# Later slots for the second-layernorm and routing stages, and the activation transpose into PSUM split into two halves

A Trainium2 kernel in raw Bass, reviewed for correctness before it was run.

## The reference

~~~python
import numpy as np
import jax
import jax.numpy as jnp
def _softmax(x, axis=-1):
    return jax.nn.softmax(x, axis=axis)
def _gelu(x):
    return jax.nn.gelu(x, approximate=True)
def _silu(x):
    return jax.nn.silu(x)
def _sigmoid(x):
    return jax.nn.sigmoid(x)
def _layernorm(x, axis=-1, eps=1e-05):
    m = jnp.mean(x, axis=axis, keepdims=True)
    v = jnp.var(x, axis=axis, keepdims=True)
    return (x - m) / jnp.sqrt(v + eps)
def _scatter_add(tgt, idx, src, axis=0):
    return tgt.at[idx].add(src)
def _segment_sum(src, seg, n):
    return jax.ops.segment_sum(src, seg, n)
kernel_name = 'mk_lm_tower_d1_tok_ids1024_r4_7cb979'
def setup_inputs(seed: int=0):
    np.random.seed(seed)
    _w = jnp.asarray
    def _rec_inputs():
        import jax
        import jax.numpy as jnp
        _rk = jax.random.key(seed)
        x = jax.random.randint(jax.random.fold_in(_rk, 1), (32, 128), 0, 200, jnp.int32)
        return x
    x = _rec_inputs()
    def _L0_tok_setup():
        import jax, jax.numpy as jnp
        import numpy as np
        NUM_LEVELS = 32
        SCALE = 0.15
        OPEN_TOKENS = jnp.array([40, 91, 123], dtype=jnp.int32)
        CLOSE_TOKENS = jnp.array([41, 93, 125], dtype=jnp.int32)
        def _compute_levels(token_ids, num_levels):
            is_open = (token_ids[..., None] == OPEN_TOKENS).any(-1)
            is_close = (token_ids[..., None] == CLOSE_TOKENS).any(-1)
            delta = is_open.astype(jnp.int32) - is_close.astype(jnp.int32)
            def step(lvl, d):
                lvl = jnp.clip(lvl + d, 0, num_levels - 1)
                return (lvl, lvl)
            init = jnp.zeros(token_ids.shape[0], dtype=jnp.int32)
            _, levels = jax.lax.scan(step, init, delta.T)
            return levels.T
        key = jax.random.key(seed)
        k1, k2 = jax.random.split(key)
        token_ids = jax.random.randint(k1, (8, 2048), 0, 200, dtype=jnp.int32)
        level_emb = jax.random.normal(k2, (NUM_LEVELS, 256), dtype=jnp.float32)
        return {'token_ids': token_ids, 'level_emb': level_emb}
    _L0_tok_all = _L0_tok_setup()
    _L0_tok_in = {k: v for k, v in _L0_tok_all.items() if k in ('level_emb',)}
    del _L0_tok_all
    def _L0_attn_setup():
        import jax, jax.numpy as jnp
        import numpy as np
        HIDDEN = 256
        STATE = 16
        BATCH = 4
        SEQ = 512
        LN_EPS = 1e-05
        def _selective_scan(x_ssm, dt, A, Bm, Cm):
            Bsz, L, D = x_ssm.shape
            N = A.shape[1]
            def step(h, inp):
                xt, dtt, bt, ct = inp
                dA = jnp.exp(A[None] * dtt[..., None])
                dB = dtt[..., None] * bt[:, None, :]
                h = dA * h + dB * xt[..., None]
                y = jnp.sum(h * ct[:, None, :], axis=-1)
                return (h, y)
            h0 = jnp.zeros((Bsz, D, N), x_ssm.dtype)
            xs = (jnp.swapaxes(x_ssm, 0, 1), jnp.swapaxes(dt, 0, 1), jnp.swapaxes(Bm, 0, 1), jnp.swapaxes(Cm, 0, 1))
            _, ys = jax.lax.scan(step, h0, xs)
            return jnp.swapaxes(ys, 0, 1)
        key = jax.random.key(seed)
        ks = jax.random.split(key, 16)
        D, N = (HIDDEN, STATE)
        s = 0.02
        return {'x': jax.random.normal(ks[0], (BATCH, SEQ, D), dtype=jnp.float32), 'w_in': jax.random.normal(ks[1], (2 * D, D), dtype=jnp.float32) * s, 'b_in': jnp.zeros((2 * D,), jnp.float32), 'w_dt': jax.random.normal(ks[2], (D, D), dtype=jnp.float32) * s, 'b_dt': jnp.zeros((D,), jnp.float32), 'A_log': jax.random.normal(ks[3], (D, N), dtype=jnp.float32), 'w_B': jax.random.normal(ks[4], (N, D), dtype=jnp.float32) * s, 'b_B': jnp.zeros((N,), jnp.float32), 'w_C': jax.random.normal(ks[5], (N, D), dtype=jnp.float32) * s, 'b_C': jnp.zeros((N,), jnp.float32), 'D': jnp.ones((D,), jnp.float32), 'w_out': jax.random.normal(ks[6], (D, D), dtype=jnp.float32) * s, 'b_out': jnp.zeros((D,), jnp.float32), 'gamma': jnp.ones((D,), jnp.float32), 'beta': jnp.zeros((D,), jnp.float32)}
    _L0_attn_all = _L0_attn_setup()
    _L0_attn_in = {k: v for k, v in _L0_attn_all.items() if k in ('w_in', 'b_in', 'w_dt', 'b_dt', 'A_log', 'w_B', 'b_B', 'w_C', 'b_C', 'D', 'w_out', 'b_out', 'gamma', 'beta')}
    del _L0_attn_all
    def _L0_ffn_setup():
        import jax, jax.numpy as jnp
        import numpy as np
        HID, FFN, E, K = (256, 1024, 8, 2)
        CAP_FACTOR = 1.25
        key = jax.random.key(seed)
        k1, k2, k3, k4 = jax.random.split(key, 4)
        B, T = (4, 512)
        x = jax.random.normal(k1, (B, T, HID), dtype=jnp.float32)
        router_w = jax.random.normal(k2, (E, HID), dtype=jnp.float32) * 0.02
        w1 = jax.random.normal(k3, (E, HID, FFN), dtype=jnp.float32) * 0.02
        w2 = jax.random.normal(k4, (E, FFN, HID), dtype=jnp.float32) * 0.02
        return {'x': x, 'router_w': router_w, 'w1': w1, 'w2': w2}
    _L0_ffn_all = _L0_ffn_setup()
    _L0_ffn_in = {k: v for k, v in _L0_ffn_all.items() if k in ('router_w', 'w1', 'w2')}
    del _L0_ffn_all
    return {'x': x, 'L0_tok_level_emb': _L0_tok_in['level_emb'], 'L0_attn_w_in': _L0_attn_in['w_in'], 'L0_attn_b_in': _L0_attn_in['b_in'], 'L0_attn_w_dt': _L0_attn_in['w_dt'], 'L0_attn_b_dt': _L0_attn_in['b_dt'], 'L0_attn_A_log': _L0_attn_in['A_log'], 'L0_attn_w_B': _L0_attn_in['w_B'], 'L0_attn_b_B': _L0_attn_in['b_B'], 'L0_attn_w_C': _L0_attn_in['w_C'], 'L0_attn_b_C': _L0_attn_in['b_C'], 'L0_attn_D': _L0_attn_in['D'], 'L0_attn_w_out': _L0_attn_in['w_out'], 'L0_attn_b_out': _L0_attn_in['b_out'], 'L0_attn_gamma': _L0_attn_in['gamma'], 'L0_attn_beta': _L0_attn_in['beta'], 'L0_ffn_router_w': _L0_ffn_in['router_w'], 'L0_ffn_w1': _L0_ffn_in['w1'], 'L0_ffn_w2': _L0_ffn_in['w2']}
def reference(x, L0_tok_level_emb, L0_attn_w_in, L0_attn_b_in, L0_attn_w_dt, L0_attn_b_dt, L0_attn_A_log, L0_attn_w_B, L0_attn_b_B, L0_attn_w_C, L0_attn_b_C, L0_attn_D, L0_attn_w_out, L0_attn_b_out, L0_attn_gamma, L0_attn_beta, L0_ffn_router_w, L0_ffn_w1, L0_ffn_w2):
    import jax
    import jax.numpy as jnp
    def _L0_tok_ref(token_ids, level_emb):
        import jax, jax.numpy as jnp
        import numpy as np
        NUM_LEVELS = 32
        SCALE = 0.15
        OPEN_TOKENS = jnp.array([40, 91, 123], dtype=jnp.int32)
        CLOSE_TOKENS = jnp.array([41, 93, 125], dtype=jnp.int32)
        def _compute_levels(token_ids, num_levels):
            is_open = (token_ids[..., None] == OPEN_TOKENS).any(-1)
            is_close = (token_ids[..., None] == CLOSE_TOKENS).any(-1)
            delta = is_open.astype(jnp.int32) - is_close.astype(jnp.int32)
            def step(lvl, d):
                lvl = jnp.clip(lvl + d, 0, num_levels - 1)
                return (lvl, lvl)
            init = jnp.zeros(token_ids.shape[0], dtype=jnp.int32)
            _, levels = jax.lax.scan(step, init, delta.T)
            return levels.T
        levels = _compute_levels(token_ids, NUM_LEVELS)
        hierarchy_pos = level_emb[levels]
        return hierarchy_pos * SCALE
    def _L0_attn_ref(x, w_in, b_in, w_dt, b_dt, A_log, w_B, b_B, w_C, b_C, D, w_out, b_out, gamma, beta):
        import jax, jax.numpy as jnp
        import numpy as np
        HIDDEN = 256
        STATE = 16
        BATCH = 4
        SEQ = 512
        LN_EPS = 1e-05
        def _selective_scan(x_ssm, dt, A, Bm, Cm):
            Bsz, L, D = x_ssm.shape
            N = A.shape[1]
            def step(h, inp):
                xt, dtt, bt, ct = inp
                dA = jnp.exp(A[None] * dtt[..., None])
                dB = dtt[..., None] * bt[:, None, :]
                h = dA * h + dB * xt[..., None]
                y = jnp.sum(h * ct[:, None, :], axis=-1)
                return (h, y)
            h0 = jnp.zeros((Bsz, D, N), x_ssm.dtype)
            xs = (jnp.swapaxes(x_ssm, 0, 1), jnp.swapaxes(dt, 0, 1), jnp.swapaxes(Bm, 0, 1), jnp.swapaxes(Cm, 0, 1))
            _, ys = jax.lax.scan(step, h0, xs)
            return jnp.swapaxes(ys, 0, 1)
        residual = x
        xz = x @ w_in.T + b_in
        x_ssm, z = jnp.split(xz, 2, axis=-1)
        z = jax.nn.silu(z)
        dt = jax.nn.softplus(x_ssm @ w_dt.T + b_dt)
        Bm = x_ssm @ w_B.T + b_B
        Cm = x_ssm @ w_C.T + b_C
        A = -jnp.exp(A_log)
        y = _selective_scan(x_ssm, dt, A, Bm, Cm)
        y = y + D[None, None, :] * x_ssm
        y = y * z
        y = y @ w_out.T + b_out
        pre = y + residual
        mu = jnp.mean(pre, axis=-1, keepdims=True)
        var = jnp.mean(jnp.square(pre - mu), axis=-1, keepdims=True)
        return (pre - mu) * jax.lax.rsqrt(var + LN_EPS) * gamma + beta
    def _L0_ffn_ref(x, router_w, w1, w2):
        import jax, jax.numpy as jnp
        import numpy as np
        HID, FFN, E, K = (256, 1024, 8, 2)
        CAP_FACTOR = 1.25
        B, T, H = x.shape
        N = B * T
        x_flat = x.reshape(N, H)
        C = max(1, int(CAP_FACTOR * N / E * K))
        logits = x_flat @ router_w.T
        probs = jax.nn.softmax(logits, axis=-1)
        top_v, top_i = jax.lax.top_k(probs, K)
        top_v = top_v / jnp.sum(top_v, axis=-1, keepdims=True)
        out = jnp.zeros_like(x_flat)
        for k in range(K):
            eid = top_i[:, k]
            gate = top_v[:, k]
            onehot = jax.nn.one_hot(eid, E, dtype=jnp.int32)
            pos = jnp.take_along_axis(jnp.cumsum(onehot, axis=0), eid[:, None], axis=1)[:, 0] - 1
            keep = pos < C
            slot = jnp.where(keep, eid * C + pos, E * C)
            buf = jnp.zeros((E * C + 1, H), dtype=x.dtype).at[slot].add(x_flat * keep[:, None].astype(x.dtype))
            expert_in = buf[:E * C].reshape(E, C, H)
            h = jax.nn.gelu(jnp.einsum('ech,ehf->ecf', expert_in, w1), approximate=False)
            y = jnp.einsum('ecf,efh->ech', h, w2)
            tok = y.reshape(E * C, H)[jnp.minimum(slot, E * C - 1)]
            out = out + tok * (gate * keep.astype(x.dtype))[:, None]
        return out.reshape(B, T, H)
    h = _L0_tok_ref(x, L0_tok_level_emb)
    h = h + _L0_attn_ref(_layernorm(h, axis=-1), L0_attn_w_in, L0_attn_b_in, L0_attn_w_dt, L0_attn_b_dt, L0_attn_A_log, L0_attn_w_B, L0_attn_b_B, L0_attn_w_C, L0_attn_b_C, L0_attn_D, L0_attn_w_out, L0_attn_b_out, L0_attn_gamma, L0_attn_beta)
    h = h + _L0_ffn_ref(_layernorm(h, axis=-1), L0_ffn_router_w, L0_ffn_w1, L0_ffn_w2)
    return h
_drawn_inputs = setup_inputs
def setup_inputs(seed=0):
    import zlib
    import numpy as np
    out = dict(_drawn_inputs(seed))
    spreads = {'L0_attn_b_in': (0.0, 0.792),
     'L0_attn_b_dt': (0.0, 0.8),
     'L0_attn_b_B': (0.0, 0.8),
     'L0_attn_b_C': (0.0, 0.8),
     'L0_attn_D': (1.0, 0.6),
     'L0_attn_b_out': (0.0, 0.8),
     'L0_attn_gamma': (1.0, 0.2),
     'L0_attn_beta': (0.0, 0.1)}
    factors = {'L0_attn_w_dt': 8.0, 'L0_attn_A_log': 8.0, 'L0_attn_w_B': 5.002, 'L0_attn_w_C': 8.0}
    for name, (base, spread) in spreads.items():
        noise = np.random.default_rng([zlib.crc32(name.encode()), seed]).standard_normal(out[name].shape)
        drawn = base * np.exp(spread * noise) if base else spread * noise
        out[name] = jnp.asarray(drawn.astype(out[name].dtype))
    for name, factor in factors.items():
        out[name] = (out[name] * factor).astype(out[name].dtype)
    return out
~~~

## The kernel before

This version passed the check below.

Parts that the change does not touch are left out, as marked.

~~~python
import concourse.bass as bass
from concourse import mybir
from contextlib import ExitStack
BATCH, SEQ = 32, 128
NTOK = BATCH * SEQ
LEVELS = 32
HID = 256
STATE = 16
FFN = 1024
EXPERTS = 8
TOPK = 2
CAP = max(1, int(1.25 * NTOK / EXPERTS * TOPK))
TOK_SCALE = 0.15
EPS = 1e-5
P = 128
GCH = P // STATE
GROUPS = HID // GCH
CHUNK = 512
NCHUNK = NTOK // CHUNK
TILES = CHUNK // P
COPIES = 3 * LEVELS
TT = 256
REGION = TOPK * CAP
DUMMY_ROW = EXPERTS * REGION
FTILES = (TOPK * NTOK + EXPERTS * (TT - 1)) // TT
NROWS = DUMMY_ROW + TT
XW = HID + EXPERTS + 1
INIT_PARTS = 9
DROP = 1.0e6
X_UP = 16.0
W_UP = 64.0
H_UP = 16.0
# ... lines 33 to 39 left out
def program(nc, x_tok, level_emb, w_inT, b_in, w_dtT, b_dt, a_log, w_BT, b_B, w_CT, b_C, d_skip,
            w_outT, b_out, gamma, beta, router_wT, w1, w2, out):
    f32, bf16, f16, i32 = mybir.dt.float32, mybir.dt.bfloat16, mybir.dt.float16, mybir.dt.int32
    ALU, ACT, AX = mybir.AluOpType, mybir.ActivationFunctionType, mybir.AxisListType
    ctx = ExitStack()
    with ctx:
        def sb(name, shape, dt=f32):
            return ctx.enter_context(nc.sbuf_tensor(name, shape, dt))
        def ps(name, shape, dt=f32):
            return ctx.enter_context(nc.psum_tensor(name, shape, dt))
        def sem(name):
            return ctx.enter_context(nc.semaphore(name))
        level_dram = nc.dram_tensor("level_scratch", [BATCH, SEQ], f32, kind="Internal").ap()
        rows_dram = nc.dram_tensor("dispatch_rows", [NROWS, XW], f32, kind="Internal").ap()
        WSEC = 2 * FFN
# ... lines 55 to 59 left out
        T_N = HID * STATE
# ... lines 61 to 74 left out
        TA, TB, TC, TZ, TDX, TRB, THB = 0, T_N, 2 * T_N, 2 * T_N + P, 2 * T_N + P + HID, 2 * T_N + P + 2 * HID, 2 * T_N + P + 3 * HID
        NTAB = 2 * T_N + P + 4 * HID
        SMALL = NTAB - TC
        table = part(0, NTAB, bf16)[0:COPIES, :]
        onehot = part(0, NTOK, bf16)[0:COPIES, :]
        HRING, ARING = 16, 4
# ... lines 81 to 85 left out
        PIECE = FFN // 2
        PIECES = 8
        stage = part(0, 2 * PIECE)
        FR = 3
# ... lines 90 to 139 left out
        NP = HID + 2 * STATE
# ... lines 141 to 157 left out
        NE = EXPERTS
# ... lines 159 to 177 left out
        FT = FTILES + 1
# ... lines 179 to 186 left out
            return stage[0:1, at:at + n]
        le = row(FT * NE).rearrange("p (i e) -> p i e", e=NE)
        le2 = row(FT * NE).rearrange("p (i e) -> p i e", e=NE)
        gt = row(NE * NT10).rearrange("p (e k) -> p e k", e=NE)
        cnt, n8, nt, ntc = row(2 * NE), row(NE), row(NE), row(NE)
        ex, bel, rw1, rw2 = row(FT), row(FT), row(FT), row(FT)
        tile_expert = sb("tile_expert", [1, FT], i32)
        tile_row = sb("tile_row", [1, FT], i32)
        tgate = [part(1, 2) for k in range(FR)]
        gate = [part(1, 2) for k in range(FR)]
        tok_i = [part(1, 2, i32) for k in range(FR)]
        bank = [ps(f"bank{k}", [P, CHUNK]) for k in range(4)]
        misc = ps("misc", [P, CHUNK])
        xbank, bbank = bank[0:2], bank[2:4] + [misc]
        ybank = ps("ybank", [P, CHUNK])
        pre = ps("pre", [P, TILES * HID])
        logit_ps = pre[:, 0:TILES * NE].rearrange("p (j e) -> p j e", e=NE)
        cnt_ps = pre[:, 64:192].rearrange("p (k f) -> p k f", k=2)
        xTp16 = misc[:, :].bitcast(f16).rearrange("p (l c t) -> p l c t", l=2, c=2)
        yb = [ybank, pre[:, 0:CHUNK], pre[:, CHUNK:2 * CHUNK]]
        ld_tok, ld_emb, ld_w, ld_p, ld_a, ld_d, ld_g = [sem(f"ld_{k}") for k in ("tok", "emb", "w", "p", "a", "d", "g")]
        consts = sem("consts")
        consts2 = sem("consts2")
        rows_init = sem("rows_init")
        vstep = sem("vstep")
        lev_out, lev_back = sem("lev_out"), sem("lev_back")
        p_var, p_std, p_x0, p_x0T, p_x0Ts, p_xz, p_xzs, p_xsT, p_xsTs, p_dbc, p_abs, p_exp = [
            sem(f"p_{k}") for k in ("var", "std", "x0", "x0T", "x0Ts", "xz", "xzs", "xsT", "xsTs", "dbc", "abs", "exp")]
        p_zc, p_ez, p_eA, p_arg, p_v, p_hi, p_r, p_mid, p_tab, p_hot = [
            sem(f"p_{k}") for k in ("zc", "ez", "eA", "arg", "v", "hi", "r", "mid", "tab", "hot")]
        x_ready, x_copied, b_ready, scan_done = sem("x_ready"), sem("x_copied"), sem("b_ready"), sem("scan_done")
        mul_v, mul_p, sum_done, v_done = sem("mul_v"), sem("mul_p"), sem("sum_done"), sem("v_done")
        pre_ready, hb_ready, var1, std1, t1_ready, h_ready = [
            sem(k) for k in ("pre_ready", "hb_ready", "var1", "std1", "t1_ready", "h_ready")]
        var2, std2, nrm2, x2_ready, hi_ready, xT_ready, xT_copied, logit_ready = [
            sem(k) for k in ("var2", "std2", "nrm2", "x2_ready", "hi_ready", "xT_ready", "xT_copied", "logit_ready")]
        hot_ready, cnt_ready, cnt_taken, route_done, scattered, h_stored = [
            sem(k) for k in ("hot_ready", "cnt_ready", "cnt_taken", "route_done", "scattered", "h_stored")]
        w_loaded = [sem("w_loaded0"), sem("w_loaded1")]
        w_hi, w_lo = sem("w_hi"), sem("w_lo")
        tiles_ready, scan_phase_over = sem("tiles_ready"), sem("scan_phase_over")
        f_in = [sem(f"f_in{k}") for k in range(FR)]
        f_tp, f_xT, f_h, f_g, f_hi, f_lo, f_y, f_tg, f_gate, f_meta, f_ys, f_out = [
            sem(f"f_{k}") for k in ("tp", "xT", "h", "g", "hi", "lo", "y", "tg", "gate", "meta", "ys", "out")]
        XPER = GROUPS + 4
        def xpos(q):
            return q if q < 4 else (q + 2 if q < 18 else q + 3)
        C_POS, Z_POS = 4, (20, 35)
        VEC_MULS = [q for q in range(GROUPS) if q % 4 == 3]
        POOL_MULS = [q for q in range(GROUPS) if q not in VEC_MULS]
        def muls_before(group_list, q):
            return sum(1 for k in group_list if k < q)
        S_GATE, S_STATS1, S_GAMMA, S_H = (21, 5), (10, 11, 12, 12), 13, 16
        S_STATS2, S_NORM2, S_LOW, S_CHOOSE, S_PLACE = 18, 21, 26, 29, 36
        A_STD1, A_STD2, A_NORM2, A_HIGH, A_TURNED = 15, 22, 23, 25, (27, 29)
        T_PROJECT, T_BASE, T_TURN, T_LOGITS, T_COUNT = (7, 9, 10, 11), 15, 26, (28, 30), 35
        P_SEND = 11
        T_SUM = 8
        def piece_slot(k):
            return 2 + 3 * k
        def wait(eng, s, n):
            if not isinstance(n, int) or n > 0:
                eng.wait_ge(s, n)
        def chunks(eng, body):
            body(0, True, False, False)
            body(1, True, True, False)
            with eng.Fori(2, NCHUNK) as c:
                body(c, True, True, True)
            body(NCHUNK, False, True, True)
            body(NCHUNK + 1, False, False, True)
        def ahead(m, u, k):
            return FR * (m + (u + k) // FR) + (u + k) % FR, (u + k) % FR, m + (u + k) // FR
        block = ctx.enter_context(nc.Block())
        @block.sync
        def _(sp_):
            dma = sp_.dma_start
            dma(x_int, x_tok).then_inc(ld_tok, 16)
            for k in range(3):
                dma(emb[k * LEVELS:(k + 1) * LEVELS, :], level_emb).then_inc(ld_emb, 16)
            dma(pro_w, w_inT.rearrange("(c p) n -> p c n", p=P)).then_inc(ld_w, 16)
            dma(bin_b, b_in.partition_broadcast(COPIES)).then_inc(ld_w, 16)
            dma(pro_p[:, :, 0:HID], w_dtT.rearrange("(c p) n -> p c n", p=P)).then_inc(ld_p, 16)
            dma(pro_p[:, :, HID:HID + STATE], w_BT.rearrange("(c p) n -> p c n", p=P)).then_inc(ld_p, 16)
            dma(pro_p[:, :, HID + STATE:NP], w_CT.rearrange("(c p) n -> p c n", p=P)).then_inc(ld_p, 16)
            dma(bp_b[:, 0:HID], b_dt.partition_broadcast(COPIES)).then_inc(ld_p, 16)
            dma(bp_b[:, HID:HID + STATE], b_B.partition_broadcast(COPIES)).then_inc(ld_p, 16)
            dma(bp_b[:, HID + STATE:NP], b_C.partition_broadcast(COPIES)).then_inc(ld_p, 16)
            dma(expA, a_log.rearrange("d n -> (d n)").partition_broadcast(COPIES)).then_inc(ld_a, 16)
            sp_.wait_ge(p_hot, 1)
            dma(level_dram, lev_c).then_inc(lev_out, 16)
            sp_.wait_ge(lev_out, 16)
            dma(lev_all, level_dram.rearrange("b t -> (b t)").partition_broadcast(COPIES)).then_inc(lev_back, 16)
            dma(d_b, d_skip.partition_broadcast(COPIES)).then_inc(ld_d, 16)
            dma(bo_b, b_out.partition_broadcast(COPIES)).then_inc(ld_d, 16)
            dma(be_b, beta.partition_broadcast(COPIES)).then_inc(ld_d, 16)
            dma(gamma_b[:, :], gamma.partition_broadcast(P)).then_inc(ld_g, 16)
            dma(wo[:, :, :], w_outT.rearrange("(c p) n -> p c n", p=P)).then_inc(ld_g, 16)
            dma(rw[:, :, :], router_wT.rearrange("(c p) n -> p c n", p=P)).then_inc(ld_g, 16)
            sp_.wait_ge(consts2, 1)
            blk = NROWS // TT // INIT_PARTS
            for k in range(INIT_PARTS):
                view = rows_dram[k * blk * TT:(k + 1) * blk * TT, :].rearrange("(t s p) w -> s p t w", p=P, s=2)
                for s in range(2):
                    dma(view[s], init_row[:, s:s + 1, :].to_broadcast([P, blk, XW])).then_inc(rows_init, 16)
            dma(out[NTOK:NTOK + TT, :].rearrange("(s p) n -> p s n", p=P), init_row[:, :, 0:HID]).then_inc(rows_init, 16)
            def load_piece(c, k):
                wait(sp_, w_lo, PIECES * c + k - 1)
                dst = stage[:, (k % 2) * PIECE:(k % 2 + 1) * PIECE]
                if k < 4:
# ... lines 296 to 303 left out
            def body(c, main, prev, prev2):
                for q in range(GROUPS):
                    if prev:
                        for k in range(PIECES):
                            if q == max(piece_slot(k - 2), 0):
                                load_piece(c - 1, k)
                        if q == S_H + 1:
                            store_h(c - 1)
            chunks(sp_, body)
# ... lines 313 to 418 left out
        def _(act):
            A = nc.scalar.activation
# ... lines 421 to 428 left out
            def split(k, v, hi):
                act.wait_ge(p_v, k + 1)
                A(hi, v, ACT.Copy).then_inc(p_hi, 1)
                act.wait_ge(p_r, k + 1)
                A(hi, v, ACT.Copy).then_inc(p_mid, 1)
            split(0, small, small_h)
            act.wait_ge(p_arg, 1)
            A(tab_v, tab_v, ACT.Exp, scale=-1.0).then_inc(p_v, 1)
            split(1, tab_v, tab_h)
            split(2, tab_v, tab_h)
            def copy_decay(c, q):
                act.wait_ge(x_ready, XPER * c + xpos(q) + 1)
                wait(act, scan_done, GROUPS * c + q - (ARING - 1))
                dst = aslot(q).rearrange("p (b t) -> p b t", t=SEQ)[:, :, 1:]
                src = xbank[xpos(q) % 2][:, :].rearrange("p (b t) -> p b t", t=SEQ)[:, :, 1:]
                A(dst, src, ACT.Copy).then_inc(x_copied, 1)
            def copy_c(c):
                wait(act, mul_v, len(VEC_MULS) * c)
                wait(act, mul_p, len(POOL_MULS) * c)
                for k in range(2):
                    act.wait_ge(x_ready, XPER * c + C_POS + k + 1)
                    A(c_sb[:, k * TT:(k + 1) * TT], xbank[(C_POS + k) % 2][:, 0:TT], ACT.Copy).then_inc(x_copied, 1)
            def copy_z(c, half):
                act.wait_ge(x_ready, XPER * c + Z_POS[half] + 1)
                wait(act, v_done, 2 * c + half - 1)
                A(z_sb, xbank[Z_POS[half] % 2][:, :], ACT.Copy).then_inc(x_copied, 1)
            def weight_hi(c, k):
                if isinstance(c, int) and c == NCHUNK - 1 and k == 0:
                    act.wait_ge(sum_done, 8 * NCHUNK)
                act.wait_ge(w_loaded[k % 2], 16 * (PIECES // 2 * c + k // 2 + 1))
                which, at = (W1H, k * PIECE) if k < 4 else (W2H, (k - 4) * PIECE)
                A(wsec(c, which, at, PIECE), stage[:, (k % 2) * PIECE:(k % 2 + 1) * PIECE], ACT.Copy, scale=W_UP).then_inc(w_hi, 1)
            def end_op(cp, q):
                if q == A_STD1:
                    act.wait_ge(var1, cp + 1)
                    A(nrm[:, 1, :], nrm[:, 0, :], ACT.Sqrt).then_inc(std1, 1)
                if q == A_STD2:
                    act.wait_ge(var2, cp + 1)
                    A(nrm[:, 1, :], nrm[:, 0, :], ACT.Sqrt).then_inc(std2, 1)
                if q == A_NORM2:
                    act.wait_ge(nrm2, cp + 1)
                    act.wait_ge(h_stored, 16 * (cp + 1))
                if q in (A_NORM2, A_NORM2 + 1):
                    for j in range(2 * (q - A_NORM2), 2 * (q - A_NORM2) + 2):
                        A(rows4[:, j, :], rows4[:, j, :], ACT.Identity, bias=nrm[:, 3, j:j + 1],
                          scale=nrm[:, 2, j:j + 1]).then_inc(x2_ready, 1)
                if q == A_HIGH:
                    act.wait_ge(x2_ready, TILES * cp + TILES)
                    wait(act, scattered, 16 * 2 * TILES * cp)
                    A(x_hi, rows4[:, :, :], ACT.Copy, scale=X_UP).then_inc(hi_ready, 1)
                for k in range(2):
                    if q == A_TURNED[k]:
                        act.wait_ge(xT_ready, cp + 1)
                        wait(act, logit_ready, 2 * cp + k)
                        A(x2T, pre[:, k * CHUNK:(k + 1) * CHUNK].rearrange("p (j c t) -> p j c t", j=2, c=2),
                          ACT.Copy).then_inc(xT_copied, 1)
            def body(c, main, prev, prev2):
                for q in range(GROUPS):
                    if main:
                        copy_decay(c, q)
                        if q == 3:
                            copy_c(c)
                        if q == 17:
                            copy_z(c, 0)
                        if q == 31:
                            copy_z(c, 1)
                    if prev:
                        for k in range(PIECES):
                            if q == piece_slot(k):
                                weight_hi(c - 1, k)
                        end_op(c - 1, q)
            chunks(act, body)
            act.drain().then_inc(scan_phase_over, 1)
            act.wait_ge(scan_phase_over, 4)
            def take_x(i, s, m):
                act.wait_ge(f_in[s], 16 * (m + 1))
                e = act.value_load(tile_expert[0:1, bass.ds(i, 1)], min_val=0, max_val=NE - 1)
                wait(act, f_gate, i - FR + 1)
                A(tgate[s][:, :].unsqueeze(2), x_in[s][:, :, bass.ds(HID + e, 1)], ACT.Tanh, scale=0.5).then_inc(f_tg, 1)
                act.wait_ge(f_tp, i + 1)
                wait(act, f_h, 4 * (i - FR + 1))
                A(x_T[s], xTp16, ACT.Copy).then_inc(f_xT, 1)
            def activate(i, s):
                for b in range(4):
                    act.wait_ge(f_h, 4 * i + b + 1)
                    wait(act, f_lo, 4 * (i - 1) + b + 1)
                    A(g_sb[b], bank[b][:, :], ACT.Gelu, scale=1.0 / (X_UP * W_UP)).then_inc(f_g, 1)
                    act.wait_ge(f_g, 4 * i + b + 1)
                    if b == 0:
                        wait(act, f_y, i - FR + 1)
                    A(h_hi[s][:, 2 * b:2 * b + 2, :], g_sb[b].rearrange("p (j t) -> p j t", j=2), ACT.Copy,
                      scale=H_UP).then_inc(f_hi, 1)
            act.wait_ge(tiles_ready, 1)
            take_x(0, 0, 0)
            activate(0, 0)
            take_x(1, 1, 0)
            def step(m, u):
                i1, s1, _ = ahead(m, u, 1)
                i2, s2, m2 = ahead(m, u, 2)
                if not isinstance(m, int) or i1 < FTILES:
                    activate(i1, s1)
                if not isinstance(m, int) or i2 < FTILES:
                    take_x(i2, s2, m2)
            for u in range(FR):
                step(0, u)
# ... lines 534 to 539 left out
        def _(dve):
# ... lines 541 to 625 left out
            dve.wait_ge(p_eA, 1)
            v.tensor_tensor(tab_v.rearrange(grid, n=STATE), expA.rearrange(grid, n=STATE),
                            dt.unsqueeze(2).to_broadcast([COPIES, HID, STATE]), ALU.mult).then_inc(p_arg, 1)
            parts(0, small, small_h, table[:, TC:NTAB])
            dve.wait_ge(lev_back, 16)
            link(v.tensor_scalar(onehot, lev_all, lvl_id[:, :], None, ALU.is_equal))
            parts(1, tab_v, tab_h, table[:, TA:TA + T_N])
            dve.wait_ge(p_tab, 2)
            v.tensor_tensor(tab_v.rearrange(grid, n=STATE), sp[3].unsqueeze(2).to_broadcast([COPIES, HID, STATE]),
                            Bl.unsqueeze(1).to_broadcast([COPIES, HID, STATE]), ALU.mult).then_inc(p_v, 1)
            parts(2, tab_v, tab_h, table[:, TB:TB + T_N])
            dve.wait_ge(ld_g, 48)
            def scan(c, q):
                dve.wait_ge(x_copied, XPER * c + xpos(q) + 1)
                dve.wait_ge(b_ready, GROUPS * c + q + 1)
                if q % 4 == 0:
                    wait(dve, sum_done, 8 * c + q // 4 - HRING // 4 + 1)
                v.tensor_tensor_scan(hslot(q), aslot(q), bbank[q % 3][:, :], 0.0, ALU.mult, ALU.add).then_inc(scan_done, 1)
            def mul(c, q):
                dve.wait_ge(scan_done, GROUPS * c + q + 1)
                dve.wait_ge(x_copied, XPER * c + C_POS + 2)
                v.tensor_tensor(hslot(q), hslot(q), c_sb, ALU.mult).then_inc(mul_v, 1)
            def gate_z(c, half):
                dve.wait_ge(sum_done, 8 * c + 4 * half + 4)
                dve.wait_ge(x_copied, XPER * c + Z_POS[half] + 1)
                wait(dve, pre_ready, 4 * c)
                v.tensor_tensor(v_sb[:, half * CHUNK:(half + 1) * CHUNK], ybank[:, :],
                                z_sb, ALU.mult).then_inc(v_done, 1)
            def weight_lo(c, k):
                dve.wait_ge(w_hi, PIECES * c + k + 1)
                hi, lo, at = (W1H, W1L, k * PIECE) if k < 4 else (W2H, W2L, (k - 4) * PIECE)
                v.scalar_tensor_tensor(wsec(c, lo, at, PIECE), stage[:, (k % 2) * PIECE:(k % 2 + 1) * PIECE], W_UP,
                                       wsec(c, hi, at, PIECE), ALU.mult, ALU.subtract).then_inc(w_lo, 1)
            def stats(src, j):
                done(v.bn_stats(bn6[:, j, :], src))
            def aggregate():
                after()
                done(v.tensor_copy(carried[:, :], bn6[:, 0, 0:1]))
                for j in range(TILES):
                    done(v.bn_aggr(mv[:, j, :], bn6[:, j, :]))
            def variance(ready):
                after()
                v.tensor_scalar(nrm[:, 0, :], mv[:, :, 1], EPS, None, ALU.add).then_inc(ready, 1)
            def end_op(cp, q):
                for j in range(TILES):
                    if q == S_STATS1[j]:
                        dve.wait_ge(pre_ready, TILES * cp + 2 * (j // 2) + 2)
                        stats(pre[:, j * HID:(j + 1) * HID], j)
                if q == S_GAMMA:
                    aggregate()
                if q in (S_GAMMA, S_GAMMA + 1):
                    if q == S_GAMMA:
                        wait(dve, xT_ready, cp)
                        after()
                    for j in range(2 * (q - S_GAMMA), 2 * (q - S_GAMMA) + 2):
                        v.scalar_tensor_tensor(rows4[:, j, :], pre[:, j * HID:(j + 1) * HID], mv[:, j, 0:1],
                                               gamma_b[:, :], ALU.subtract, ALU.mult).then_inc(t1_ready, 1)
                    if q == S_GAMMA:
                        variance(var1)
                if q == S_H - 1:
                    dve.wait_ge(std1, cp + 1)
                    done(v.reciprocal(nrm[:, 2, :], nrm[:, 1, :]))
                if q in (S_H, S_H + 1):
                    if q == S_H:
                        after()
                        dve.wait_ge(t1_ready, TILES * cp + TILES)
                        dve.wait_ge(hb_ready, cp + 1)
                    for j in range(2 * (q - S_H), 2 * (q - S_H) + 2):
                        v.scalar_tensor_tensor(rows4[:, j, :], rows4[:, j, :], nrm[:, 2, j:j + 1],
                                               pre[:, j * HID:(j + 1) * HID], ALU.mult, ALU.add).then_inc(h_ready, 1)
                if q in (S_STATS2, S_STATS2 + 1):
                    if q == S_STATS2:
                        dve.wait_ge(h_ready, TILES * cp + TILES)
                    for j in range(2 * (q - S_STATS2), 2 * (q - S_STATS2) + 2):
                        stats(rows4[:, j, :], j)
                if q == S_STATS2 + 2:
                    aggregate()
                    variance(var2)
                if q == S_NORM2:
                    dve.wait_ge(std2, cp + 1)
                    done(v.reciprocal(nrm[:, 2, :], nrm[:, 1, :]))
                if q == S_NORM2 + 1:
                    after()
                    v.scalar_tensor_tensor(nrm[:, 3, :], mv[:, :, 0], -1.0, nrm[:, 2, :], ALU.mult,
                                           ALU.mult).then_inc(nrm2, 1)
                if q == S_LOW:
                    dve.wait_ge(hi_ready, cp + 1)
                    v.scalar_tensor_tensor(x_lo, rows4[:, :, :], X_UP, x_hi, ALU.mult, ALU.subtract)
            def first_max(src, k, i):
                m = top[:, k, :]
                if i == 0:
                    done(v.tensor_reduce(m, src, AX.X, ALU.max))
                elif i == 1:
                    done(v.tensor_tensor(eq[:, :, :], src, m.unsqueeze(2).to_broadcast([P, TILES, NE]), ALU.is_ge))
                elif i == 2:
                    done(v.tensor_tensor_scan(cs[:, :], segmask[:, :], eq[:, :, :].rearrange("p j e -> p (j e)"), 0.0,
                                              ALU.mult, ALU.add))
                else:
                    return v.scalar_tensor_tensor(hot[:, :, k, :], cs[:, :].rearrange("p (j e) -> p j e", e=NE), 1.0,
                                                  eq[:, :, :], ALU.is_equal, ALU.mult)
            def choose(cp, i):
                if i == 0:
                    dve.wait_ge(logit_ready, 2 * cp + 2)
                    done(v.tensor_copy(lg[:, :, :], logit_ps))
                    return
# ... lines 731 to 751 left out
            CHOOSE_STEPS, PLACE_STEPS = 13, 12
# ... lines 753 to 785 left out
            def routing(cp, q, odd):
                i = 2 * (q - S_CHOOSE) + odd
                if 0 <= i < CHOOSE_STEPS:
                    choose(cp, i)
                i = 2 * (q - S_PLACE) + odd
                if 0 <= i < PLACE_STEPS:
                    place(cp, i)
            def body(c, main, prev, prev2):
                for q in range(GROUPS):
# ... lines 795 to 802 left out
                    if main:
                        for k in VEC_MULS:
                            if q == max(k, 4) + 1:
                                mul(c, k)
                        if q == S_GATE[0]:
                            gate_z(c, 0)
                    if prev:
                        for k in range(PIECES):
                            if q == piece_slot(k):
                                weight_lo(c - 1, k)
                        if q == S_GATE[1]:
                            gate_z(c - 1, 1)
                        end_op(c - 1, q)
# ... lines 816 to 818 left out
            LN_STEPS, CHOOSE_COUNT, PLACE_COUNT = TILES + (1 + TILES) + 1, 14, 15
            PER_BODY = 2 * LN_STEPS + CHOOSE_COUNT + PLACE_COUNT
# ... lines 821 to 849 left out
            def low_half(i, s):
                for b in range(4):
                    dve.wait_ge(f_hi, 4 * i + b + 1)
                    if b == 0:
                        wait(dve, f_y, i - FR + 1)
                    pair = "p (j t) -> p j t"
                    v.scalar_tensor_tensor(h_lo[s][:, 2 * b:2 * b + 2, :], g_sb[b].rearrange(pair, j=2), H_UP,
                                           h_hi[s][:, 2 * b:2 * b + 2, :], ALU.mult, ALU.subtract).then_inc(f_lo, 1)
            def meta(i, s, m):
                back = 0.5 / (H_UP * W_UP)
                dve.wait_ge(f_tg, i + 1)
                wait(dve, f_ys, i - FR + 1)
                v.tensor_scalar(gate[s][:, :], tgate[s][:, :], back, back, ALU.mult, ALU.add).then_inc(f_gate, 1)
                dve.wait_ge(f_in[s], 16 * (m + 1))
                wait(dve, f_out, 32 * (i - FR + 1))
                v.tensor_copy(tok_i[s][:, :].unsqueeze(2), x_in[s][:, :, XW - 1:XW].bitcast(i32)).then_inc(f_meta, 1)
            def evacuate(i, s):
                dve.wait_ge(f_y, i + 1)
                dve.wait_ge(f_gate, i + 1)
                wait(dve, f_out, 32 * (i - FR + 1))
                last = None
                for k in range(2):
# ... lines 872 to 893 left out
        def _(pe):
# ... lines 895 to 907 left out
                last = nc.tensor.transpose(misc[:, k * COPIES:(k + 1) * COPIES], xz[:, k * P:(k + 1) * P], ident[0:COPIES, 0:COPIES])
            last.then_inc(p_xsT, 1)
            pe.wait_ge(p_xsTs, 1)
            pe.wait_ge(ld_p, 96)
            for k in range(2):
                last = mm(ybank[0:COPIES, 0:NP], rowsT[:, k, :], pro_p[:, k, :], start=(k == 0), stop=(k == 1))
            last.then_inc(p_dbc, 1)
            pe.wait_ge(p_tab, 3)
            pe.wait_ge(ld_g, 48)
            def hot_cols(c, at, n):
                return onehot[:, bass.ds(c * CHUNK + at, n)]
            def expand(c, pos_, lhsT, at=0, n=CHUNK):
                wait(pe, x_copied, XPER * c + pos_ - 1)
                mm(xbank[pos_ % 2][:, 0:n], lhsT, hot_cols(c, at, n), start=True, stop=True).then_inc(x_ready, 1)
            def expand_decay(c, q):
                expand(c, xpos(q), table[:, TA + q * P:TA + (q + 1) * P])
                if q == 3:
                    for k in range(2):
                        expand(c, C_POS + k, table[:, TC:TC + P], k * TT, TT)
                if q == 17:
                    expand(c, Z_POS[0], table[:, TZ:TZ + P])
                if q == 31:
                    expand(c, Z_POS[1], table[:, TZ + P:TZ + 2 * P])
            def expand_input(c, q):
                wait(pe, scan_done, GROUPS * c + (q - 2 if q > 2 else (-1, 0, -2)[q]))
                mm(bbank[q % 3][:, :], table[:, TB + q * P:TB + (q + 1) * P], hot_cols(c, 0, CHUNK),
                   start=True, stop=True).then_inc(b_ready, 1)
            def sum_states(c, b):
                half, blk = b // 4, b % 4
                if blk == 0:
                    wait(pe, v_done, 2 * c + half)
                    mm(ybank[:, :], table[:, TDX + half * P:TDX + (half + 1) * P], hot_cols(c, 0, CHUNK), start=True, stop=False)
                q1 = 4 * b + 4
                pe.wait_ge(mul_v, len(VEC_MULS) * c + muls_before(VEC_MULS, q1))
                pe.wait_ge(mul_p, len(POOL_MULS) * c + muls_before(POOL_MULS, q1))
                for m in range(4):
                    last = mm(ybank[32 * m:32 * m + 32, :], sel[:, blk, :], hslot(4 * b + m), start=False, stop=(blk == 3))
                last.then_inc(sum_done, 1)
            def project_out(cp, j):
                if j == 0:
                    pe.wait_ge(v_done, 2 * cp + 2)
                    wait(pe, cnt_taken, cp)
                o = pre[:, j * HID:(j + 1) * HID]
                for half in range(2):
                    at = half * CHUNK + j * P
                    mm(o, v_sb[:, at:at + P], wo[:, half, :], start=(half == 0), stop=False)
                mm(o, hot_cols(cp, j * P, P), table[:, TRB:TRB + HID], start=False, stop=True).then_inc(pre_ready, 1)
            def row_base_terms(cp):
                pe.wait_ge(t1_ready, TILES * cp + TILES)
                for j in range(TILES):
                    last = mm(pre[:, j * HID:(j + 1) * HID], hot_cols(cp, j * P, P), table[:, THB:THB + HID], start=True, stop=True)
                last.then_inc(hb_ready, 1)
            def turn_x2(cp):
                pe.wait_ge(x2_ready, TILES * cp + TILES)
                for j in range(TILES):
                    for k in range(2):
                        at = j * HID + k * P
                        last = nc.tensor.transpose(pre[:, at:at + P], rows4[:, j, k * P:(k + 1) * P], ident[:, :])
                last.then_inc(xT_ready, 1)
            def logits(cp, part_):
                pe.wait_ge(xT_copied, 2 * cp + part_ + 1)
                for j in range(2):
                    for k in range(2):
                        last = mm(logit_ps[:, 2 * part_ + j, :], x2T[:, j, k, :], rw[:, k, :], start=(k == 0), stop=(k == 1))
                last.then_inc(logit_ready, 1)
            def count_pairs(cp):
                pe.wait_ge(hot_ready, cp + 1)
                oh = hot[:, :, :, :].rearrange("p j k e -> p (j k e)")
                mm(cnt_ps[:, 0, :], tri[:, :], oh, start=True, stop=True)
                mm(cnt_ps[:, 1, :], ones[:, :], oh, start=True, stop=True).then_inc(cnt_ready, 1)
            def body(c, main, prev, prev2):
                for q in range(GROUPS):
                    if main:
                        for k in ((0, 1) if q == 0 else (q + 1,)):
                            if k < GROUPS:
                                expand_decay(c, k)
                        expand_input(c, q)
                        if q >= T_SUM and (q - T_SUM) % 4 == 0:
                            sum_states(c, (q - T_SUM) // 4)
                    if prev:
                        if q < T_SUM and q % 4 == 0:
                            sum_states(c - 1, (q + GROUPS - T_SUM) // 4)
                        for j in range(TILES):
                            if q == T_PROJECT[j]:
                                project_out(c - 1, j)
                        if q == T_BASE:
                            row_base_terms(c - 1)
                        if q == T_TURN:
                            turn_x2(c - 1)
                        for k in range(2):
                            if q == T_LOGITS[k]:
                                logits(c - 1, k)
                    if prev2 and q + GROUPS == T_COUNT:
                        count_pairs(c - 2)
            chunks(pe, body)
            pe.drain().then_inc(scan_phase_over, 1)
            pe.wait_ge(scan_phase_over, 4)
            pe.wait_ge(tiles_ready, 1)
            pe.wait_ge(w_lo, PIECES * NCHUNK)
            def expert_of(i):
                return pe.value_load(tile_expert[0:1, bass.ds(i, 1)], min_val=0, max_val=NE - 1)
            def turn_rows(i, s, m):
                pe.wait_ge(f_in[s], 16 * (m + 1))
                wait(pe, f_xT, i)
                for k in range(2):
                    halves = x_in[s][:, k, 0:HID].bitcast(f16)
                    for l in range(2):
                        for c in range(2):
                            last = nc.tensor.transpose(xTp16[:, l, c, k * P:(k + 1) * P],
                                                       halves[:, l * HID + c * P:l * HID + (c + 1) * P], ident16[:, :])
                last.then_inc(f_tp, 1)
            def first_product(i, s):
                e = expert_of(i)
                pe.wait_ge(f_xT, i + 1)
                for j in range(8):
                    b = j // 2
                    if j % 2 == 0:
                        wait(pe, f_g, 4 * (i - 1) + b + 1)
                    o = bank[b][:, (j % 2) * TT:(j % 2 + 1) * TT]
                    for c in range(2):
                        at = c * FFN + j * P
                        wh, wl = wsec(e, W1H, at, P), wsec(e, W1L, at, P)
                        mm(o, wh, x_T[s][:, 0, c, :], start=(c == 0), stop=False)
                        mm(o, wh, x_T[s][:, 1, c, :], start=False, stop=False)
                        last = mm(o, wl, x_T[s][:, 0, c, :], start=False, stop=(c == 1))
                    if j % 2 == 1:
                        last.then_inc(f_h, 1)
            def second_product(i, s):
                e = expert_of(i)
                pe.wait_ge(f_lo, 4 * i + 4)
                wait(pe, f_ys, i - FR + 1)
                for k in range(2):
                    o = yb[s][:, k * HID:(k + 1) * HID]
                    for j in range(8):
                        hh, hl = h_hi[s][:, j, k * P:(k + 1) * P], h_lo[s][:, j, k * P:(k + 1) * P]
                        wh, wl = wsec(e, W2H, j * HID, HID), wsec(e, W2L, j * HID, HID)
                        mm(o, hh, wh, start=(j == 0), stop=False)
                        mm(o, hh, wl, start=False, stop=False)
                        last = mm(o, hl, wh, start=False, stop=(j == 7))
                last.then_inc(f_y, 1)
            turn_rows(0, 0, 0)
            first_product(0, 0)
            turn_rows(1, 1, 0)
# ... lines 1051 to 1066 left out
def kernel(**inputs):
# ... lines 1068 to 1085 left out
    for name, value in laid.items():
        value = np.ascontiguousarray(value)
        arrays[f"in_{name}"] = value
        args.append(nc.dram_tensor(f"in_{name}", value.shape, mybir.dt.from_np(value.dtype), kind="ExternalInput").ap())
    out = nc.dram_tensor("out_0", (NTOK + TT, HID), mybir.dt.float32, kind="ExternalOutput").ap()
# ... lines 1091 to 1094 left out
~~~

## The change

The change re-times the per-chunk tail work (first-norm finish, second layernorm, transpose, logits, expert choice) inside the 32-slot software pipeline, so that each engine meets its inputs with less stalling. The transpose of the normalised rows is split by PSUM bank. The first half starts once two of the four row tiles are normalised. `xT_ready` therefore counts two per chunk, and its waits in the scalar and vector programs are rescaled to match.

~~~diff
--- before.py
+++ after.py
@@ -235,12 +235,12 @@
         VEC_MULS = [q for q in range(GROUPS) if q % 4 == 3]
         POOL_MULS = [q for q in range(GROUPS) if q not in VEC_MULS]
         def muls_before(group_list, q):
             return sum(1 for k in group_list if k < q)
-        S_GATE, S_STATS1, S_GAMMA, S_H = (21, 5), (10, 11, 12, 12), 13, 16
-        S_STATS2, S_NORM2, S_LOW, S_CHOOSE, S_PLACE = 18, 21, 26, 29, 36
-        A_STD1, A_STD2, A_NORM2, A_HIGH, A_TURNED = 15, 22, 23, 25, (27, 29)
-        T_PROJECT, T_BASE, T_TURN, T_LOGITS, T_COUNT = (7, 9, 10, 11), 15, 26, (28, 30), 35
+        S_GATE, S_STATS1, S_GAMMA, S_H = (21, 5), (10, 11, 12, 12), 13, 17
+        S_STATS2, S_NORM2, S_LOW, S_CHOOSE, S_PLACE = 19, 22, 27, 30, 36
+        A_STD1, A_STD2, A_NORM2, A_HIGH, A_TURNED = 16, 23, 25, 27, (28, 30)
+        T_PROJECT, T_BASE, T_TURN, T_LOGITS, T_COUNT = (7, 9, 10, 11), 17, (27, 29), (29, 31), 36
         P_SEND = 11
         T_SUM = 8
         def piece_slot(k):
             return 2 + 3 * k
@@ -477,9 +477,9 @@
                     wait(act, scattered, 16 * 2 * TILES * cp)
                     A(x_hi, rows4[:, :, :], ACT.Copy, scale=X_UP).then_inc(hi_ready, 1)
                 for k in range(2):
                     if q == A_TURNED[k]:
-                        act.wait_ge(xT_ready, cp + 1)
+                        act.wait_ge(xT_ready, 2 * cp + k + 1)
                         wait(act, logit_ready, 2 * cp + k)
                         A(x2T, pre[:, k * CHUNK:(k + 1) * CHUNK].rearrange("p (j c t) -> p j c t", j=2, c=2),
                           ACT.Copy).then_inc(xT_copied, 1)
             def body(c, main, prev, prev2):
@@ -674,9 +674,9 @@
                 if q == S_GAMMA:
                     aggregate()
                 if q in (S_GAMMA, S_GAMMA + 1):
                     if q == S_GAMMA:
-                        wait(dve, xT_ready, cp)
+                        wait(dve, xT_ready, 2 * cp)
                         after()
                     for j in range(2 * (q - S_GAMMA), 2 * (q - S_GAMMA) + 2):
                         v.scalar_tensor_tensor(rows4[:, j, :], pre[:, j * HID:(j + 1) * HID], mv[:, j, 0:1],
                                                gamma_b[:, :], ALU.subtract, ALU.mult).then_inc(t1_ready, 1)
@@ -956,11 +956,11 @@
                 pe.wait_ge(t1_ready, TILES * cp + TILES)
                 for j in range(TILES):
                     last = mm(pre[:, j * HID:(j + 1) * HID], hot_cols(cp, j * P, P), table[:, THB:THB + HID], start=True, stop=True)
                 last.then_inc(hb_ready, 1)
-            def turn_x2(cp):
-                pe.wait_ge(x2_ready, TILES * cp + TILES)
-                for j in range(TILES):
+            def turn_x2(cp, part_):
+                pe.wait_ge(x2_ready, TILES * cp + 2 * part_ + 2)
+                for j in (2 * part_, 2 * part_ + 1):
                     for k in range(2):
                         at = j * HID + k * P
                         last = nc.tensor.transpose(pre[:, at:at + P], rows4[:, j, k * P:(k + 1) * P], ident[:, :])
                 last.then_inc(xT_ready, 1)
@@ -991,11 +991,11 @@
                             if q == T_PROJECT[j]:
                                 project_out(c - 1, j)
                         if q == T_BASE:
                             row_base_terms(c - 1)
-                        if q == T_TURN:
-                            turn_x2(c - 1)
                         for k in range(2):
+                            if q == T_TURN[k]:
+                                turn_x2(c - 1, k)
                             if q == T_LOGITS[k]:
                                 logits(c - 1, k)
                     if prev2 and q + GROUPS == T_COUNT:
                         count_pairs(c - 2)
~~~

## The check

The check is the build for the chip, then a run in the instruction-level simulator with its race detector on. The run must end, and the outputs must be finite and agree with the reference within bounds. The ways it can end:

A. it passes
B. a data race: two accesses to the same memory (SBUF, PSUM or DRAM) that nothing orders, a PSUM bank conflict among them
C. a semaphore race: a wait that different increments can meet, or an increment or clear that is not ordered with a wait and can change what the wait sees
D. deadlock or hang: instructions wait on each other for ever, whether the build finds the cycle, the simulator stops, or the run times out
E. NaN or inf turns up in an output or on the way
F. wrong values: finite, but they differ from the reference by more than the check allows
G. a read of memory that was never written or still holds another tile's data, or an access out of bounds
H. the build refuses the kernel: no space, an operand or instruction that the hardware rules do not allow, or a check of the builder such as low-precision accumulation
I. the chip stops the program with an error

## The review, before the run

`GROUPS` is 32, `pre` is two PSUM banks (tiles 0,1 and tiles 2,3), and `logit_ps` and `cnt_ps` both lie in bank 0.

**xT_ready counts.** PE now increments twice per chunk, once in each `turn_x2(cp, part_)`. ACT waits for `2 * cp + k + 1`. DVE waits for `2 * cp` before `S_GAMMA` overwrites `rows4`, which means every turn of earlier chunks. For chunk 0 the integer 0 skips the wait. PE is the only visible incrementer. No visible wait keeps the old scale.

**x2_ready.** ACT increments once per tile, tiles 0,1 at slot 25 and tiles 2,3 at slot 26. Part 0 needs `4cp+2` and part 1 needs `4cp+4`, which match the tiles they read. ACT writes tiles 2,3 while PE may read tiles 0,1, at disjoint addresses.

**PSUM banks.**
- Turn 0 (PE 27) writes bank 0. The last DVE reads of `pre` (`S_H`) precede it through `h_ready`, `nrm2` and `x2_ready`.
- ACT copies bank 0 at slot 28.
- At PE slot 29 the loop runs k=0 first, so `logits(0)` waits for `xT_copied` and only then writes bank 0. Turn 1 then writes bank 1, which nobody is reading.
- ACT copies bank 1 at slot 30, after `logit_ready` `2cp+1` has freed `x2T`.
- `logits(1)` at PE 31 waits for that copy. DVE reads the logits only after `2cp+2`.
- `project_out` waits for `cnt_taken`, and bank 1 is free because PE already waited on the second `xT_copied`.

**Deadlock by slots.** PE slot p needs scans through p-3, so DVE stuck in slot q can wait on PE up to about slot q+3.
- DVE 17 waits on `hb_ready` from PE 17, which needs only `t1_ready` from DVE 13 and 14.
- DVE 16 waits on `std1` from ACT 16, which needs `var1` from DVE 13.
- DVE 22 waits on `std2` from ACT 23. ACT 23 needs scans through 19 and `weight_hi` piece 7. That load needs `w_lo` of piece 5, issued at DVE 17 ahead of `S_H`. No cycle.
- DVE 27 waits on `hi_ready` from ACT 27, which needs scans through 23.
- DVE 30 waits on PE 31, which needs scans through 28 and the ACT 30 copy. ACT 30 needs PE 29, and PE 29 needs ACT 28. Even if routing ran before `scan(c, 30)`, scan 29 is done.

**Wrap into the next body.** `S_CHOOSE` 30 with 13 steps ends at slot 36 with i=12, odd 0. `S_PLACE` also starts at 36. `routing` calls `choose` before `place`, so `hot_ready` is out before any wait on the counts. `T_COUNT` 36 gives q=4, where PE first runs `sum_states(c-1, 7)`. That needs all muls of c-1. `copy_c` at ACT 3 already needs the same muls, so they come earlier. Then `count_pairs` runs. No step is lost between bodies, because slots 30 and 31 run under `prev` and slots 32 to 36 under `prev2`.

**Reused buffers.** `nrm[:, 2]` is rewritten at DVE 16 of the next chunk, after DVE waited on `hi_ready`, which follows ACT's last use. `store_h` moves to slot 18, still after load 7 at 17, and ACT still waits on `h_stored`. `x_hi` still waits on `scattered`. The slots of `z_sb`, `c_sb` and the rings do not move.

**Shapes and numerics.** The transposes, layouts and arithmetic are the same. All slots lie in 0..31 or wrap correctly.

**Least trusted.** The vstep bookkeeping is not shown. Body 1 now holds choose steps 0 to 3 instead of 0 to 5. A running counter with `PER_BODY` per trip absorbs that, since a steady trip's total is unchanged, but a hard-coded start would not. Second is slot 36, where `choose(12)` and `place(0)` are now adjacent. No visible DVE self-wait separated them before either, so any ordering they need should already be inside the steps.

A 87%, B 3%, C 2%, D 4%, E 0.5%, F 2%, G 0.5%, H 0.8%, I 0.2%

Forecast: A

## The result

The version passed the check.

## Which parts matter

Each of these was run through the same check:

- the change without its part at lines 481 to 481 (from `act.wait_ge(xT_ready, cp + 1)`) of the kernel before: failed with a data race ("PsumBankConflict: PSUM bank conflict (core 0): Activation READ(pre) and the earlier PE WRITE(pre) both use PSUM bank 7, partitions 0-31, and nothing orders them: the earlier instruction is PE instruction #228 and engine Activation is only synchronized with PE instructions through #224. Two engines may not access one 2048-byte PSUM bank within the same 32-partition quadrant at the same time, reads included and whether or not their bytes overlap (here partitions 0-127 on PE and 0-127 on Activation): the bank is one single-ported RAM per partition and the h")
- the change without its part at lines 678 to 678 (from `wait(dve, xT_ready, cp)`) of the kernel before: passed the check

## Why

**The scalar wait is what holds the split together.** `turn_x2(cp, part_)` ends in `last.then_inc(xT_ready, 1)` and now runs twice per chunk, so a chunk adds two. ACT asks for `2 * cp + k + 1` before it copies half `k` of `pre`. With cp=0 that is 1 for half 0 and 2 for half 1.

With the old line `act.wait_ge(xT_ready, cp + 1)`, both halves ask for 1, and turn 0 alone supplies it. The other wait, `wait(act, logit_ready, 2 * cp + k)`, does not cover the gap. In PE slot 29 the loop over k runs `logits(c - 1, 0)` first and `turn_x2(c - 1, 1)` after it, so the logits increment says nothing about the second turn.

The run without this part failed with a PSUM bank conflict: "Activation READ(pre) and the earlier PE WRITE(pre) both use PSUM bank 7". Counting the visible one-bank tensors `bank0` to `bank3`, `misc` and `ybank`, `pre` takes banks 6 and 7, so bank 7 is the second half. The message has ACT synchronized through PE #224 and the write at #228. The gap of four matches the four transposes of part 1, issued directly after the last logits matmul.

**The vector wait is rescaled but not load-bearing.** The run that kept `wait(dve, xT_ready, cp)` passed. Before DVE reaches `S_GAMMA` of chunk cp, it has executed step 0 of `choose` for chunk cp-1, at slot 30 of the previous body. There it waits for `logit_ready` at 2(cp-1)+2 = 2cp. PE gives that increment in `logits(cp-1, 1)` at slot 31, after both turns and after a wait on the second `xT_copied`. So PE has finished reading the old `rows4` either way. The smaller threshold is met earlier than the new one, so it cannot hang.

**x2_ready.** ACT normalises tiles 0 and 1 at slot 25 and tiles 2 and 3 at slot 26, one increment each. `pe.wait_ge(x2_ready, TILES * cp + 2 * part_ + 2)` gives 4cp+2 and 4cp+4. A threshold of 4cp+2 for both parts would not by itself let PE read tiles 2 and 3 too early: before turn 1, PE slot 29 runs `logits(c - 1, 0)`, which waits for ACT's copy at slot 28, and ACT issues that copy after its own wait for 4cp+4 at `A_HIGH` (not run).

**Bank use.** `logits(0)` writes the first bank only after ACT's copy of it (`xT_copied`). Turn 1 is issued after `logits(0)`, so ACT's copy of the first bank is done before PE writes the second. The two halves meet bank boundaries because `pre` holds `TILES * HID` = 1024 fp32 and each half is `CHUNK` = 512. With the waits as printed, PE writes nothing in `pre` while ACT copies a half, so the semaphores already keep the two engines apart.

**x2T.** There is one buffer for both halves. ACT's second copy waits for `logit_ready` 2cp+1, so the first logits have read it.

**Slots.** DVE slot 30 waits for PE slot 31, whose `expand_input` needs scans 0 to 28. ACT's copy at slot 30 waits for PE slot 29. The chain keeps the one-slot gap it had before (29 against 30). Moving `T_COUNT` to 36 follows the last choose step to slot 36, where `routing` calls `choose` before `place`. The run ended, so no cycle exists in the shown sizes.

**Not settled.** The bookkeeping behind `after()` and `done()` is not among the printed lines. Body 1 now holds four choose steps instead of six, and the pass shows that the bookkeeping absorbs this, not how. No run isolates the slot numbers or the two new thresholds on `x2_ready`.

## On a chip

The pass says nothing about whether the new slots save time, which is the point of moving them; no timing is shown. On a chip, the conflict of the reduced version would raise error 1004 and mostly return wrong data where the two accesses overlap in time, by the Trainium skill's page "PSUM — Partial Sum Buffer". The pass closes that for the accesses it ran, but no chip run is shown.

## The review in hindsight

The forecast was right, and the step that decided it was the paragraph on xT_ready counts: "PE now increments twice per chunk", with ACT waiting for `2 * cp + k + 1`. The run with the old scalar wait confirms that this line carries the change. The bank walk also has the order that makes it necessary for the second half: `logits(0)` before turn 1 in PE slot 29.

One real shortfall is that the review treated the two rescaled waits alike. It said of DVE's `2 * cp` that it "means every turn of earlier chunks", which is true, but did not ask whether anything else already gives that order. The visible `dve.wait_ge(logit_ready, 2 * cp + 2)` in step 0 of `choose` does, and the run with the old DVE wait passed. Asking the same question of ACT would have shown `logit_ready` falling short there.

The place given least trust, the vstep bookkeeping, did not fail.

## What to carry to other kernels

When one semaphore increment is split into several, rescale every wait on it and give each consumer the number of the part it needs. A wait left on the old scale is met too early, so where nothing else orders the pair it shows up as a race rather than a hang. For each wait, check whether another semaphore already orders the same pair: here `logit_ready` covered the DVE wait but not the ACT wait. Where two engines may work on the parts at the same time, split PSUM work on bank boundaries, since two engines in one bank and quadrant conflict even at different bytes.
